# A change to a kernel

A Trainium2 kernel in Tile. Each change is traced through the code before it is run; then its result is given, and at the end why.

## The kernel

This version passes the check below. Parts that the changes do not touch are left out, as marked.

~~~python
from contextlib import ExitStack
import concourse.bass as bass
import concourse.tile as tile
from concourse import mybir
from concourse._compat import with_exitstack
from concourse.masks import make_identity
F32 = mybir.dt.float32
BF16 = mybir.dt.bfloat16
F16 = mybir.dt.float16
I32 = mybir.dt.int32
AF = mybir.ActivationFunctionType
OP = mybir.AluOpType
AX = mybir.AxisListType
P = 128
ALPHA = 0.2
EPS = 1e-5
TILES = 34
GT = 5
PITCH = 36
CHUNK = 18
RUN = 84
KC = 4
def bcast(ap, parts=P):
    return bass.AP(tensor=ap.tensor, offset=ap.offset, ap=[[0, parts], *[list(x) for x in ap.ap]])
@with_exitstack
def kernel_body(ctx: ExitStack, tc: tile.TileContext, x, src, dst, w_heads, b_heads, a_heads,
# ... lines 27 to 29 left out
    N, F = x.shape
    E = src.shape[0]
    H, D = b_heads.shape
    HD = H * D
    R1 = HD + H
    R2 = F + 1
    NE = w1.shape[0]
    KF = F // P
    KH = HD // P
    NB = -(-N // P)
    LAST = N - (NB - 1) * P
    EP = P - 1
    W = CHUNK * KC
    SEGS = -(-E // (EP * W))
    EC = SEGS * W
    FULL = E // EC
    REST = E - FULL * EC
    LO = 2 * W
    PG = 7
    assert P - 16 < FULL < EP and LO < REST and W * PG <= 512
    CAP = TILES * P
    PIT = PITCH * P
    SLOTS = NB * PIT
    assert 2 * NB <= P and RUN <= (PITCH - TILES - 1) * P
    CB = 7
    assert NB % CB == 0 and NB % PG == 0
    tiles = [TILES] * NB
    mean_tiles = (E - N) * LAST // N + LAST
    tiles[NB - 1] = min(TILES, -(-(mean_tiles + 256) // (P * GT)) * GT)
    RBL = 3
    NCH = -(-NB // RBL)
    ZROW = NB * P
    dram = ctx.enter_context(tc.tile_pool(name="dram", bufs=1, space=bass.MemoryType.DRAM))
    srt = dram.tile([2 * SLOTS + E + RUN, 1], F16, name="srt")
    srow = dram.tile([NB * PIT], BF16, name="srow")
    tab1 = dram.tile([NB * P + 1, R1], F32, name="tab1")
    ssrc1 = dram.tile([NB * P, H], F32, name="ssrc1")
    ssrc2 = dram.tile([NB * P, 1], F32, name="ssrc2")
    tab2 = dram.tile([NB * P + 1, R2], F32, name="tab2")
    const = ctx.enter_context(tc.tile_pool(name="const", bufs=1))
    banks = {}
    def psum_of(stage, es, **bufs):
        assert sum(bufs.values()) <= 8
        banks["pool"] = es.enter_context(tc.tile_pool(name=f"psum_{stage}", bufs=1, space=bass.MemoryType.PSUM))
        banks["bufs"] = bufs
    def bank(tag, name):
        return banks["pool"].tile([P, 512], F32, tag=tag, name=name, bufs=banks["bufs"][tag])
    ident = const.tile([P, P], F32, name="ident")
    make_identity(nc, ident)
    iota_n = const.tile([P, P], F32, name="iota_n")
    nc.gpsimd.iota(iota_n, pattern=[[1, P]], base=0, channel_multiplier=0, allow_small_or_imprecise_dtypes=True)
    iota_p = const.tile([P, 1], F32, name="iota_p")
    nc.gpsimd.iota(iota_p, pattern=[[0, 1]], base=0, channel_multiplier=1, allow_small_or_imprecise_dtypes=True)
    iota_e = const.tile([P, NE], F32, name="iota_e")
    nc.gpsimd.iota(iota_e, pattern=[[1, NE]], base=0, channel_multiplier=0, allow_small_or_imprecise_dtypes=True)
    zero = const.tile([1, R1], F32, name="zero")
    nc.vector.memset(zero, 0.0)
    nc.sync.dma_start(tab1[ZROW:, :], zero)
    nc.sync.dma_start(tab2[ZROW:, :], zero[:, :R2])
    dst_idx = [const.tile([P, RBL * PITCH], I32, name=f"dst_idx{c}") for c in range(NCH)]
    sloc = [const.tile([P, RBL * PITCH], F32, name=f"sloc{c}") for c in range(NCH)]
    over_i = const.tile([1, 1], I32, name="over_i")
    good = const.tile([P, 1], F32, name="good")
    far = const.tile([P, 2], I32, name="far")
    far_block = const.tile([P, 1], F32, name="far_block")
    far_good = const.tile([P, 1], F32, name="far_good")
    far_dst = const.tile([P, 1], I32, name="far_dst")
    far_src = const.tile([P, 1], I32, name="far_src")
    far_at = const.tile([P, NB], F32, name="far_at")
    s1 = const.tile([P, NB, H], F32, name="s1")
    s2 = const.tile([P, NB, 1], F32, name="s2")
    sel1 = const.tile([P, NB, 3, H], BF16, name="sel1")
    sel2 = const.tile([P, NB, 3, 1], BF16, name="sel2")
    def pieces(pool, to, of, k):
        left = pool.tile([P, NB, k], F32, name=f"left{k}")
        nc.vector.tensor_copy(to[:, :, 0, :], of)
        nc.vector.tensor_sub(left, of, to[:, :, 0, :])
        nc.vector.tensor_copy(to[:, :, 1, :], left)
        nc.vector.tensor_sub(left, left, to[:, :, 1, :])
        nc.vector.tensor_copy(to[:, :, 2, :], left)
    mid = ctx.enter_context(tc.tile_pool(name="mid_c", bufs=1))
    C2 = F + 2
    sort = ExitStack()
    psum_of("sort", sort, up=1, pos=1, run=1, pt=1, ph=2, pk=2)
    sp = sort.enter_context(tc.tile_pool(name="sort", bufs=1))
    sw = sort.enter_context(tc.tile_pool(name="sort_w", bufs=2))
    src_i = sp.tile([EP, EC], I32, name="src_i")
    dst_i = sp.tile([EP, EC], I32, name="dst_i")
    dig = sp.tile([EP, EC], F16, name="dig")
    kept = sp.tile([EP, 2, EC], F16, name="kept")
    tmp = sp.tile([EP, EC], I32, name="tmp")
    def load_edges(engine, to, of, lo, hi):
        rows = of[:FULL * EC].rearrange("(p c) -> p c", c=EC)
        for r0, r1 in ((0, P - 16), (P - 16, FULL)):
            engine.dma_start(to[r0:r1, lo:hi], rows[r0:r1, lo:hi])
        hi = min(hi, REST)
        engine.dma_start(to[FULL:FULL + 1, lo:hi], of[FULL * EC + lo:FULL * EC + hi].rearrange("(p c) -> p c", p=1))
    def blocks_of(lo, hi):
        nc.vector.tensor_single_scalar(tmp[:, lo:hi], src_i[:, lo:hi], 7, op=OP.logical_shift_right)
        if lo == 0:
            nc.vector.tensor_copy(dig[:, lo:hi], tmp[:, lo:hi])
        else:
            nc.scalar.copy(dig[:, lo:hi], tmp[:, lo:hi])
    def numbers_kept():
        nc.vector.tensor_scalar(src_i, src_i, P - 1, 3, op0=OP.bitwise_and, op1=OP.logical_shift_left)
        nc.vector.tensor_single_scalar(tmp, dst_i, 10, op=OP.logical_shift_right)
        nc.vector.scalar_tensor_tensor(kept[:, 0, :], src_i, 8.0, tmp, op0=OP.add, op1=OP.add)
        nc.vector.tensor_single_scalar(dst_i, dst_i, 1023, op=OP.bitwise_and)
        nc.scalar.copy(kept[:, 1, :], dst_i)
    block_no = sp.tile([EP, NB, KC], F16, name="block_no")
    place_no = sp.tile([EP, RUN, KC], F16, name="place_no")
    before = sp.tile([P, P], F16, name="before")
    eye = sp.tile([P, P], F16, name="eye")
    ones = sp.tile([P, P], F32, name="ones")
    none = sp.tile([P, NB * PITCH // 3], F16, name="none")
    B2 = 2 * NB
    whats = [sp.tile([EP, CHUNK * B2 + P - B2, KC], F16, name=f"what{i}") for i in range(2)]
    start = sp.tile([P, 1], F32, name="start")
    count = sp.tile([P, SEGS * KC], F16, name="count")
    end = sp.tile([P, 1 + SEGS * KC], F32, name="end")
    left = sp.tile([EP, EC], F16, name="left")
    seg = [{} for _ in range(SEGS)]
    def by_column(of, g):
        return of[:, g * W:(g + 1) * W].rearrange("p (j k) -> p j k", k=KC)
    def over(of, n):
        return of[:, :, None, :].to_broadcast([EP, CHUNK, n, KC])
    def each(of, n):
        return of[:, None, :, :].to_broadcast([EP, CHUNK, n, KC])
    def lefts(g0, g1):
        cols = slice(g0 * W, g1 * W)
        digs = dig[:, cols].rearrange("p (s j k) -> p s j k", j=CHUNK, k=KC)
        to = left[:, cols].rearrange("p (s j k) -> p s j k", j=CHUNK, k=KC)
        nc.vector.memset(left[:, cols], 0.0)
        for d in range(1, CHUNK):
            same = sw.tile([EP, 7, CHUNK - 1, KC], F16, name="same")[:, :g1 - g0, d - 1:, :]
            nc.vector.tensor_tensor(same, digs[:, :, d:, :], digs[:, :, :CHUNK - d, :], op=OP.is_equal)
            nc.vector.tensor_add(to[:, :, d:, :], to[:, :, d:, :], same)
    def rows_of_blocks(g):
        here = seg[g]["here"] = sw.tile([EP, CHUNK, NB, KC], F16, name="here", bufs=4)
        nc.vector.tensor_tensor(here, over(by_column(dig, g), NB), each(block_no, NB), op=OP.is_equal)
    def counts_before(g):
        here = seg[g]["here"]
        up_ps = bank("up", "up_ps")
        for j in range(CHUNK):
            nc.tensor.matmul(up_ps[:, :NB * KC], before[:EP, :], here[:, j].rearrange("p b k -> p (b k)"),
                             start=(j == 0), stop=(j == CHUNK - 1))
        up = seg[g]["up"] = sw.tile([P, NB, KC], F16, name="up", bufs=3)
        nc.scalar.copy(up.rearrange("p b k -> p (b k)"), up_ps[:, :NB * KC])
        for i in range(2):
            nc.sync.dma_start(count[i * NB:(i + 1) * NB, g * KC:(g + 1) * KC], up[EP:, :, :])
    def places_before(g):
        mine = seg[g]["mine"] = sw.tile([EP, CHUNK, NB, KC], F16, name="mine", bufs=2)
        nc.vector.tensor_mul(mine, seg[g]["here"], each(seg[g]["up"][:EP], NB))
    def places(g):
        mine = seg[g]["mine"]
        pos = seg[g]["pos"] = bank("pos", "pos")
        for b in range(0, NB, PG):
            nc.tensor.matmul(pos[:, :W * PG], eye[:EP, :], mine[:, :, b:b + PG, :], start=(b == 0), stop=(b == NB - PG))
    def both_sides(g):
        place = sw.tile([EP, W], F16, name="place")
        sums = sw.tile([EP, W], F32, name="sums")
# ... lines 191 to 194 left out
        slot = seg[g]["slot"] = sw.tile([EP, CHUNK, RUN, KC], F16, name="slot")
# ... lines 196 to 203 left out
        to = seg[g]["to"] = sw.tile([P, KC], I32, name="to", bufs=4)
        nc.vector.tensor_copy(to[:B2], end[:B2, c0:c0 + KC])
    def append(g):
        run_ps = bank("run", "run_ps")
        for k in range(KC):
            for j in range(CHUNK):
                nc.tensor.matmul(run_ps[:, k * RUN:(k + 1) * RUN], whats[g % 2][:, j * B2:j * B2 + P, k], seg[g]["slot"][:, j, :, k],
                                 start=(j == 0), stop=(j == CHUNK - 1))
        run = sw.tile([P, KC, RUN], F16, name="run", bufs=3)
        nc.scalar.copy(run[:B2].rearrange("p k r -> p (k r)"), run_ps[:B2, :KC * RUN])
        for k in range(KC):
            nc.gpsimd.indirect_dma_start(
                out=srt, out_offset=bass.IndirectOffsetOnAxis(ap=seg[g]["to"][:B2, k:k + 1], axis=0),
                in_=run[:B2, k, :], in_offset=None)
        seg[g] = None
    C1 = HD + 2 * H
    wt = sp.tile([P, KF, C1], F32, name="wt")
    bias = sp.tile([P, C1], F32, name="bias")
    BR = 65
    bias_b = sp.tile([P, C1], BF16, name="bias_b")
    bias3 = sp.tile([BR, C1], BF16, name="bias3")
    three = sp.tile([BR, P], BF16, name="three")
    a_s = [sp.tile([P, H, D], F32, name=f"a_{i}") for i in range(2)]
    chunks = {}
    blocks = {}
    def feature_weights():
        pr = sp.tile([P, H, D], F32, name="pr")
# ... lines 231 to 241 left out
    def load_x(c):
        xc = sw.tile([P, CB, F], F32, name="xc", bufs=2)
        c0 = c * CB
        full = min(CB, N // P - c0)
        if full < CB:
            nc.vector.memset(xc[:, full, :], 0.0)
            nc.sync.dma_start(xc[:LAST, full, :], x[(NB - 1) * P:, :])
        nc.sync.dma_start(xc[:, :full, :], x[c0 * P:(c0 + full) * P, :].rearrange("(b p) f -> p b f", p=P))
        chunks[c] = {"x": xc}
    def spread(c):
        st = sw.tile([P, CB, nc.vector.BN_STATS_DIM], F32, name="st")
        mv = chunks[c]["mv"] = sw.tile([P, CB, 2], F32, name="mv")
        for i in range(CB):
            nc.vector.bn_stats(st[:, i, :], chunks[c]["x"][:, i, :])
            nc.vector.bn_aggr(mv[:, i, :], st[:, i, :])
        rstd = chunks[c]["rstd"] = sw.tile([P, CB], F32, name="rstd")
        nc.vector.tensor_scalar_add(rstd, mv[:, :, 1], EPS)
        nc.scalar.activation(rstd, rstd, AF.Sqrt)
    def scales(c):
        rstd = chunks[c]["rstd"]
        nc.vector.reciprocal(rstd, rstd)
        shift = chunks[c]["shift"] = sw.tile([P, CB], F32, name="shift")
        nc.vector.scalar_tensor_tensor(shift, chunks[c]["mv"][:, :, 0], -1.0, rstd, op0=OP.mult, op1=OP.mult)
    def normed_x(b):
        c, i = chunks[b // CB], b % CB
        xn = blocks[b] = sw.tile([P, F], F32, name="xn", bufs=2)
        nc.scalar.activation(xn, c["x"][:, i, :], AF.Identity, scale=c["rstd"][:, i:i + 1], bias=c["shift"][:, i:i + 1])
    def turned_x(b):
        pt = bank("pt", "pt")
        for k in range(KF):
            nc.tensor.transpose(pt[:, k * P:(k + 1) * P], blocks[b][:, k * P:(k + 1) * P], ident)
        blocks[b] = pt
    def turned_copy(b):
        xt = sw.tile([P, KF, P], F32, name="xt", bufs=3)
        nc.scalar.copy(xt.rearrange("p k n -> p (k n)"), blocks[b][:, :F])
        blocks[b] = xt
    def products(b):
        ph = bank("ph", "ph")
        pk = bank("pk", "pk")
        for to, cols in ((ph, slice(0, HD)), (pk[:, :2 * H], slice(HD, C1))):
            for k in range(KF):
                nc.tensor.matmul(to, blocks[b][:, k, :], wt[:, k, cols], start=(k == 0), stop=False)
            nc.tensor.matmul(to, three, bias3[:, cols], start=False, stop=True)
        blocks[b] = ph, pk
    def table_rows(b):
        ph, pk = blocks.pop(b)
        row = sw.tile([P, C1], F32, name="row", bufs=2)
        nc.scalar.copy(row[:, HD:], pk[:, :2 * H])
        nc.scalar.copy(row[:, :HD], ph)
        nc.scalar.copy(s1[:, b, :], row[:, R1:])
        nc.sync.dma_start(tab1[b * P:(b + 1) * P, :], row[:, :R1])
    def tick(n):
        for stage, behind in ((table_rows, 4), (products, 3), (turned_copy, 2), (turned_x, 1), (normed_x, 0)):
            if 0 <= n - behind < NB:
                stage(n - behind)
        if (n + 3) % CB == 0 and n + 3 < NB:
            spread((n + 3) // CB)
        if (n + 1) % CB == 0 and n + 1 < NB:
            scales((n + 1) // CB)
            if (n + 1) // CB + 1 < NB // CB:
                load_x((n + 1) // CB + 1)
    gam = mid.tile([P, KH], F32, name="gam")
    bet = mid.tile([P, KH], F32, name="bet")
    wo = mid.tile([P, KH, C2], F32, name="wo")
    bo = mid.tile([P, C2], F32, name="bo")
    ao = sp.tile([P, 2, F], F32, name="ao")
    ones_m = sp.tile([P, P], F32, name="ones_m")
    def load_middle():
        with nc.allow_non_contiguous_dma(reason="a column of 128 features"):
            nc.sync.dma_start(gam, g_heads.rearrange("h d -> (h d)").rearrange("(k p) -> p k", p=P))
            nc.sync.dma_start(bet, beta_heads.rearrange("h d -> (h d)").rearrange("(k p) -> p k", p=P))
        nc.sync.dma_start(wo[:, :, :F], w_out.rearrange("(k p) n -> p k n", p=P))
        nc.sync.dma_start(bo[:, :F], bcast(b_out))
        nc.sync.dma_start(ao, bcast(a_out.rearrange("(s f) -> s f", s=2)))
    def middle_weights():
        pr = sp.tile([P, H, D], F32, name="pr").rearrange("p h d -> p (h d)")[:, :F]
        for i in range(2):
            for of in [wo[:, k, :] for k in range(KH)] + [bo]:
                nc.vector.scalar_tensor_tensor(pr, of[:, :F], 1.0, ao[:, 1 - i, :], op0=OP.mult, op1=OP.mult,
                                               accum_out=of[:, F + i:F + i + 1])
        pw = bank("ph", "pw")
        for k in range(KH):
            nc.tensor.matmul(pw[:, :C2], ones_m, wo[:, k, :], start=(k == 0), stop=(k == KH - 1))
        nc.vector.tensor_sub(bo, bo, pw[:, :C2])
    with tc.manual_schedule():
# ... lines 327 to 337 left out
        nc.gpsimd.iota(block_no, pattern=[[1, NB], [0, KC]], base=0, channel_multiplier=0,
                       allow_small_or_imprecise_dtypes=True)
        nc.gpsimd.iota(place_no, pattern=[[1, RUN], [0, KC]], base=0, channel_multiplier=0,
                       allow_small_or_imprecise_dtypes=True)
# ... lines 342 to 348 left out
        nc.vector.tensor_scalar(before, iota_n, iota_p, None, op0=OP.is_gt)
# ... lines 350 to 356 left out
        nc.vector.tensor_single_scalar(start, iota_p, float(NB), op=OP.is_ge)
        nc.vector.tensor_scalar_mul(start, start, float(SLOTS - NB * PIT))
        nc.vector.scalar_tensor_tensor(start, iota_p, float(PIT), start, op0=OP.mult, op1=OP.add)
        nc.vector.tensor_copy(end[:, :1], start)
        blocks_of(0, LO)
        stages = [(places_before, 2), (rows_of_blocks, 4), (append, 0), (counts_before, 3), (places, 2), (both_sides, 1)]
        FIRST = -4
# ... lines 364 to 379 left out
        most = sp.tile([P, 3], F32, name="most")
        cap = sp.tile([P, 1], F32, name="cap")
# ... lines 382 to 386 left out
        sums = sp.tile([P, 2, NB], F32, name="sums")
# ... lines 388 to 391 left out
        first = sp.tile([P, NB], F32, name="first")
# ... lines 393 to 395 left out
        own = sp.tile([P, NB], F32, name="own_far")
        nc.vector.tensor_scalar(own, up_to[:, NB:2 * NB], iota_p, None, op0=OP.is_gt)
        nc.vector.scalar_tensor_tensor(own, up_to[:, :NB], iota_p, own, op0=OP.is_le, op1=OP.mult)
        nc.vector.tensor_reduce(far_good, own, axis=AX.X, op=OP.add)
        at = sp.tile([P, 2], F32, name="at")
        picked = sp.tile([P, 2, NB], F32, name="picked")
        nc.vector.tensor_mul(picked[:, 0, :], own, first)
        nc.vector.tensor_mul(picked[:, 1, :], own, iota_n[:, :NB])
        nc.vector.tensor_reduce(at, picked, axis=AX.X, op=OP.add)
# ... lines 405 to 424 left out
    def read_back(pool, c):
        n = min(RBL, NB - c * RBL) * PITCH
        t0 = c * RBL * PIT
        got = pool.tile([P, 2, P], F16, name="got", bufs=2)
        for i in range(2):
            nc.sync.dma_start(got[:n, i, :], srt[i * SLOTS + t0:i * SLOTS + t0 + n * P, :].rearrange(
                "(t p) k -> t (p k)", p=P))
        yield
        num = pool.tile([P, P], I32, name="num")
        nc.vector.tensor_scalar_mul(num[:n], got[:n, 0, :], good[:n])
        own = pool.tile([P, P], I32, name="own")
        nc.vector.tensor_single_scalar(own[:n], num[:n], 3, op=OP.logical_shift_right)
        lf = pool.tile([P, P], F32, name="lf")
        nc.vector.tensor_scalar_add(lf[:n], own[:n], -1.0)
        nc.vector.tensor_single_scalar(num[:n], num[:n], 7, op=OP.bitwise_and)
        df = pool.tile([P, P], F32, name="df")
        nc.vector.scalar_tensor_tensor(df[:n], num[:n], 1024.0, got[:n, 1, :], op0=OP.mult, op1=OP.add)
        void = pool.tile([P, P], F32, name="void")
        nc.vector.tensor_single_scalar(void[:n], lf[:n], 0.0, op=OP.is_lt)
        nc.vector.scalar_tensor_tensor(df[:n], void[:n], float(2 * ZROW), df[:n], op0=OP.mult, op1=OP.add)
        nc.vector.tensor_scalar_min(df[:n], df[:n], float(ZROW))
        lb = pool.tile([P, P], BF16, name="lb", bufs=2)
        nc.vector.tensor_copy(lb[:n], lf[:n])
        pe = bank("mid", "pe")
        nc.tensor.transpose(pe[:, :n], df[:n, :], ident[:n, :n])
        nc.tensor.transpose(pe[:, P:P + n], lf[:n, :], ident[:n, :n])
        yield
        nc.sync.dma_start(srow[t0:t0 + n * P].rearrange("(t p) -> t p", p=P), lb[:n])
        nc.vector.tensor_copy(dst_idx[c][:, :n], pe[:, :n])
        nc.vector.tensor_copy(sloc[c][:, :n], pe[:, P:P + n])
    def read_far(pool):
        got = pool.tile([P, 2, 32], F16, name="got_far")
# ... lines 457 to 461 left out
        num = pool.tile([P, 2], I32, name="num_far")
# ... lines 463 to 465 left out
        f = pool.tile([P, 3], F32, name="f_far")
# ... lines 467 to 477 left out
    def edge_weights(pool, ee, sc):
        lr = pool.tile(list(sc.shape), F32, name="lr", bufs=2)
        nc.vector.scalar_tensor_tensor(lr, sc, ALPHA, sc, op0=OP.mult, op1=OP.max)
        nc.scalar.activation(ee, lr, AF.Exp, scale=-1.0)
    def edges(es, layer, table, sel, ssrc, k, width, block_done, more=None):
        row = width + k
        GB = 6 if k > 1 else 8
        RB = 6
        eb = es.enter_context(tc.tile_pool(name=f"edge_b{layer}", bufs=1))
        if k > 1:
            iota_ps = bank("iota", "iota_ps")
            nc.vector.tensor_copy(iota_ps[:, :P], iota_n)
        groups = [(b, g) for b in range(NB) for g in range(-(-tiles[b] // GT))]
        now = [{} for _ in groups]
        accs = {}
        def tile_of(n, name, shape, bufs, dtype=F32):
            now[n][name] = eb.tile(shape, dtype, name=name, bufs=bufs)
            return now[n][name]
        def where(n):
            b, g = groups[n]
            return b, b // RBL, (b % RBL) * PITCH + g * GT
        def size(n):
            b, g = groups[n]
            return min(GT, tiles[b] - g * GT)
        far_gt = eb.tile([P, row], F32, name="far_gt")
        far_ee = eb.tile([P, k], F32, name="far_ee")
        def far_messages():
# ... lines 505 to 507 left out
            ss = eb.tile([P, k], F32, name="far_ss")
# ... lines 509 to 516 left out
            nc.vector.tensor_add(ss, ss, far_gt[:, width:])
            edge_weights(eb, far_ee, ss)
            yield
            if k > 1:
                hv = far_gt[:, :width].rearrange("p (h d) -> p h d", h=k)
                nc.vector.tensor_mul(hv, hv, far_ee[:, :, None].to_broadcast([P, k, width // k]))
        def sources(n):
            b, g = groups[n]
            r0 = b * PIT + g * GT * P
            rb = tile_of(n, "rb", [P, GT * P], RB, BF16)
            nc.sync.dma_start(rb[:, :size(n) * P], bcast(srow[r0:r0 + size(n) * P]))
        def gather(n):
            b, c, t0 = where(n)
            gt = tile_of(n, "gt", [P, GT, row], GB)
            for j in range(size(n)):
                nc.gpsimd.indirect_dma_start(
                    out=gt[:, j, :], out_offset=None, in_=table,
                    in_offset=bass.IndirectOffsetOnAxis(ap=dst_idx[c][:, t0 + j:t0 + j + 1], axis=0))
        def one_hot(n):
            ot = tile_of(n, "ot", [P, GT * P], 3, BF16)
            cols = size(n) * P
            nc.vector.tensor_scalar(ot[:, :cols], now[n]["rb"][:, :cols], iota_p, None, op0=OP.is_equal)
        def source_sums(n):
            ot = now[n]["ot"]
            ps = now[n]["ps"] = bank("ps", "ps")
            for j in range(size(n)):
                nc.tensor.matmul(ps[:, j * 3 * k:(j + 1) * 3 * k], ot[:, j * P:(j + 1) * P],
                                 sel[:, groups[n][0]].rearrange("p t k -> p (t k)"), start=True, stop=True)
        def weigh(n):
            nt = size(n)
            ssum = eb.tile([P, GT, k], F32, name="ssum", bufs=2)[:, :nt]
            nc.vector.tensor_reduce(ssum, now[n]["ps"][:, :nt * 3 * k].rearrange("p (j t k) -> p j k t", j=nt, t=3),
                                    axis=AX.X, op=OP.add)
            nc.vector.tensor_add(ssum, ssum, now[n]["gt"][:, :nt, width:])
            if k > 1:
                ee = now[n]["ee"] = bank("ee", "ee")[:, :nt * k].rearrange("p (j k) -> p j k", j=nt)
            else:
                ee = tile_of(n, "ee", [P, GT, k], 3)[:, :nt]
            edge_weights(eb, ee, ssum)
        def messages(n):
            b, c, t0 = where(n)
            nt = size(n)
            gt, ee = now[n]["gt"][:, :nt], now[n]["ee"]
            hot = tile_of(n, "hot", [P, GT, P], 3)[:, :nt]
            sl = sloc[c][:, t0:t0 + nt]
            if k > 1:
                nc.vector.tensor_tensor(hot, iota_ps[:, None, :P].to_broadcast([P, nt, P]),
                                        sl[:, :, None].to_broadcast([P, nt, P]), op=OP.is_equal)
                msg = tile_of(n, "msg", [P, GT, width], 3)[:, :nt]
                nc.vector.tensor_mul(msg.rearrange("p j (h d) -> p j h d", h=k),
                                     gt[:, :, :width].rearrange("p j (h d) -> p j h d", h=k),
                                     ee[:, :, :, None].to_broadcast([P, nt, k, width // k]))
            else:
                now[n]["msg"] = gt
                for j in range(nt):
                    nc.vector.tensor_scalar(hot[:, j, :], iota_n, sl[:, j:j + 1], ee[:, j, :],
                                            op0=OP.is_equal, op1=OP.mult)
            if n + 1 == len(groups) or groups[n + 1][0] > b:
                far_hot = tile_of(n, "far_hot", [P, P], 2)
                nc.vector.tensor_scalar(far_hot, iota_n, far_at[:, b:b + 1], None if k > 1 else far_ee,
                                        op0=OP.is_equal, **({} if k > 1 else {"op1": OP.mult}))
        def add(n):
            b, g = groups[n]
            if g == 0:
                accs[b] = bank("acc", "acc")
            for j in range(size(n)):
                nc.tensor.matmul(accs[b][:, :width], now[n]["hot"][:, j, :], now[n]["msg"][:, j, :width],
                                 start=(g == 0 and j == 0), stop=False)
            last = "far_hot" in now[n]
            if last:
                nc.tensor.matmul(accs[b][:, :width], now[n]["far_hot"], far_gt[:, :width], start=False, stop=True)
            now[n] = None
            return b if last else None
        stages = [(weigh, 2), (messages, 1), (source_sums, 4), (add, 0), (one_hot, 5), (sources, 5 + RB), (gather, GB)]
        running = []
        t = -5 - RB
        with tc.manual_schedule():
            if layer == 1:
                for _ in read_back(eb, 0):
                    pass
                running.append((t, read_back(eb, 1)))
            running.append((-5, far_messages()))
            while t < len(groups) or running or (more and more(len(groups))):
                if layer == 1 and 0 <= t < len(groups) and t % (RBL * -(-TILES // GT)) == 0:
                    c = groups[t][0] // RBL + 2
                    if c < NCH:
                        running.append((t, read_back(eb, c)))
                for stage, ahead in stages:
                    if 0 <= t + ahead < len(groups):
                        b = stage(t + ahead)
                        if b is not None:
                            running.append((t + 2, block_done(b, accs.pop(b)[:, :width])))
                for of in list(running):
                    if of[0] <= t and next(of[1], True):
                        running.remove(of)
                if more and t < len(groups):
                    more()
                t += 1
    def every_edge(es, layer, table, ssrc, k, width):
        row = width + k
        rows = NB * P
        EP = 125
        EC = E // EP
        assert EP * EC == E
        gd = es.enter_context(tc.tile_pool(name=f"any_d{layer}", bufs=1, space=bass.MemoryType.DRAM))
        gc = es.enter_context(tc.tile_pool(name=f"any_c{layer}", bufs=1))
        gw = es.enter_context(tc.tile_pool(name=f"any_w{layer}", bufs=1))
        sums = gd.tile([rows + P, width], F32, name=f"sums{layer}")
        zeros = gc.tile([P, width], F32, name="zeros")
        nc.vector.memset(zeros, 0.0)
        for b in range(NB + 1):
            nc.sync.dma_start(sums[b * P:(b + 1) * P, :], zeros)
        lower = gc.tile([P, P], F32, name="lower")
        nc.vector.tensor_scalar(lower, iota_n, iota_p, None, op0=OP.is_lt)
        with tc.For_i(0, EC, 1) as i:
            si = gw.tile([EP, 1], I32, name="si")
            nc.sync.dma_start(si, src.rearrange("(p c) -> p c", p=EP)[:, bass.ds(i, 1)])
            di = gw.tile([EP, 1], I32, name="di")
            nc.sync.dma_start(di, dst.rearrange("(p c) -> p c", p=EP)[:, bass.ds(i, 1)])
            gt = gw.tile([EP, row], F32, name="gt_any")
            nc.gpsimd.indirect_dma_start(out=gt, out_offset=None, in_=table,
                                         in_offset=bass.IndirectOffsetOnAxis(ap=di, axis=0))
            sg = gw.tile([EP, k], F32, name="sg")
            nc.gpsimd.indirect_dma_start(out=sg, out_offset=None, in_=ssrc,
                                         in_offset=bass.IndirectOffsetOnAxis(ap=si, axis=0))
            nc.vector.tensor_add(sg, sg, gt[:, width:])
            ee = gw.tile([EP, k], F32, name="ee_any")
            edge_weights(gw, ee, sg)
            hv = gt[:, :width].rearrange("p (h d) -> p h d", h=k)
            nc.vector.tensor_mul(hv, hv, ee[:, :, None].to_broadcast([EP, k, width // k]))
            sf = gw.tile([EP, 1], F32, name="sf")
            nc.vector.tensor_copy(sf, si)
            wide = gw.tile([EP, P], F32, name="wide")
            nc.vector.tensor_copy(wide, sf.to_broadcast([EP, P]))
            pt = bank("pt", "pt_any")
            nc.tensor.transpose(pt[:, :EP], wide, ident[:EP, :EP])
            same = gw.tile([EP, EP], F32, name="same")
            nc.vector.tensor_scalar(same, pt[:EP, :EP], sf, None, op0=OP.is_equal)
            prev = gw.tile([EP, EP], F32, name="prev")
            nc.vector.tensor_mul(prev, same, lower[:EP, :EP])
            many = gw.tile([EP, 1], F32, name="many")
            nc.vector.tensor_reduce(many, prev, axis=AX.X, op=OP.max)
            to = gw.tile([EP, 1], F32, name="to")
            nc.vector.tensor_scalar(to, iota_p[:EP], float(rows), sf, op0=OP.add, op1=OP.subtract)
            nc.vector.scalar_tensor_tensor(to, to, many, sf, op0=OP.mult, op1=OP.add)
            ti = gw.tile([EP, 1], I32, name="ti")
            nc.vector.tensor_copy(ti, to)
            acc = bank("acc", "acc_any")
            nc.tensor.matmul(acc[:EP, :width], same, gt[:, :width], start=True, stop=True)
            old = gw.tile([EP, width], F32, name="old")
            nc.gpsimd.indirect_dma_start(out=old, out_offset=None, in_=sums,
                                         in_offset=bass.IndirectOffsetOnAxis(ap=ti, axis=0))
            nc.vector.tensor_add(old, old, acc[:EP, :width])
            nc.gpsimd.indirect_dma_start(out=sums, out_offset=bass.IndirectOffsetOnAxis(ap=ti, axis=0),
                                         in_=old, in_offset=None)
        return sums
    def middle(ms):
        mw = ms.enter_context(tc.tile_pool(name="mid_w", bufs=2))
        def block_done(b, acc):
            av = acc.rearrange("p (h d) -> p h d", h=H)
            mean = mw.tile([P, H], F32, name="mean")
            nc.vector.tensor_reduce(mean, av, axis=AX.X, op=OP.add)
            nc.vector.tensor_scalar_mul(mean, mean, 1.0 / D)
            hc = mw.tile([P, H, D], F32, name="hc")
            nc.vector.tensor_sub(hc, av, mean[:, :, None].to_broadcast([P, H, D]))
            sq = mw.tile([P, H, D], F32, name="sq")
            nc.scalar.activation(sq, hc, AF.Square)
            yield
            rs = mw.tile([P, H], F32, name="rs")
            nc.vector.tensor_reduce(rs, sq, axis=AX.X, op=OP.add)
            nc.vector.tensor_scalar(rs, rs, 1.0 / D, EPS, op0=OP.mult, op1=OP.add)
            nc.scalar.activation(rs, rs, AF.Sqrt)
            yield
            nc.vector.reciprocal(rs, rs)
            nc.vector.tensor_mul(hc, hc, rs[:, :, None].to_broadcast([P, H, D]))
            hf = hc.rearrange("p h d -> p (h d)")
            pt = bank("mid", "pt2")
            for k in range(KH):
                nc.tensor.transpose(pt[:, k * P:(k + 1) * P], hf[:, k * P:(k + 1) * P], ident)
            yield
            yield
            ht = mw.tile([P, KH, P], F32, name="ht")
            ex = mw.tile([P, KH, P], F32, name="ex")
            for k in range(KH):
                nc.scalar.activation(ht[:, k, :], pt[:, k * P:(k + 1) * P], AF.Relu, scale=gam[:, k:k + 1],
                                     bias=bet[:, k:k + 1])
                nc.scalar.activation(ex[:, k, :], pt[:, k * P:(k + 1) * P], AF.Exp, scale=gam[:, k:k + 1],
                                     bias=bet[:, k:k + 1])
            yield
            nc.vector.scalar_tensor_tensor(ht, ex, 1.0, ht, op0=OP.min, op1=OP.add)
            ph = bank("mid", "ph2")
            for k in range(KH):
                nc.tensor.matmul(ph[:, :C2], ht[:, k, :], wo[:, k, :], start=(k == 0), stop=(k == KH - 1))
            yield
            yield
            row = mw.tile([P, C2], F32, name="row2")
            nc.vector.tensor_add(row, ph[:, :C2], bo)
            nc.sync.dma_start(tab2[b * P:(b + 1) * P, :], row[:, :R2])
            with nc.allow_non_contiguous_dma(reason="one element of a node"):
                nc.sync.dma_start(ssrc2[b * P:(b + 1) * P, :], row[:, R2:])
            nc.vector.tensor_copy(s2[:, b, :], row[:, R2:])
        return block_done
    def tail(ts):
        BB = 4
        tp = ts.enter_context(tc.tile_pool(name="tok_c", bufs=1))
        tw = ts.enter_context(tc.tile_pool(name="tok_w", bufs=2))
        gam2 = tp.tile([P, F], F32, name="gam2")
        nc.scalar.dma_start(gam2, bcast(g_out))
        bet2 = tp.tile([P, F], F32, name="bet2")
        nc.scalar.dma_start(bet2, bcast(beta_out))
        rws = tp.tile([P, KF, NE], F32, name="rws")
        nc.scalar.dma_start(rws, router.rearrange("(k p) e -> p k e", p=P))
        w1s = tp.tile([P, NE, KF, F], F32, name="w1s")
        nc.scalar.dma_start(w1s, w1.rearrange("e (k p) n -> p e k n", p=P))
        b1s = tp.tile([P, NE, KF], F32, name="b1s")
        nc.scalar.dma_start(b1s, b1)
        b2s = tp.tile([NE, F], F32, name="b2s")
        nc.scalar.dma_start(b2s, b2)
        w2s = tp.tile([P, NE, KF, F], F32, name="w2s")
        for e in range(NE):
            nc.scalar.dma_start(w2s[:, e], w2[e].rearrange("(k p) n -> p k n", p=P))
        def load_x(c0):
            xq = tw.tile([P, BB, F], F32, name="xq", bufs=4)
            nb = min(BB, NB - c0)
            full = min(nb, N // P - c0)
            if full < nb:
                nc.vector.memset(xq[:, full, :], 0.0)
                nc.sync.dma_start(xq[:LAST, full, :], x[(NB - 1) * P:, :])
            if full:
                nc.sync.dma_start(xq[:, :full, :], x[c0 * P:(c0 + full) * P, :].rearrange("(b p) f -> p b f", p=P))
            return xq
        def scale_of(of):
            s6 = tw.tile([P, nc.vector.BN_STATS_DIM], F32, name="s6")
            m2 = tw.tile([P, 2], F32, name="m2")
            nc.vector.bn_stats(s6, of)
            nc.vector.bn_aggr(m2, s6)
            r = tw.tile([P, 1], F32, name="r")
            nc.vector.tensor_scalar_add(r, m2[:, 1:], EPS)
            nc.scalar.activation(r, r, AF.Sqrt)
            return m2, r
        def normed(to, of, m2, r):
            nc.vector.reciprocal(r, r)
            nc.vector.tensor_scalar(to, of, m2[:, 0:1], r, op0=OP.subtract, op1=OP.mult)
        state = {"next": load_x(0), "credit": 0.0}
        todo = []
        def block_done(b, acc):
            i = b % BB
            c0 = b - i
            nb = min(BB, NB - c0)
            if i == 0:
                while len(todo) > 1:
                    more(1)
                state["x"] = state["next"]
                if c0 + BB < NB:
                    state["next"] = load_x(c0 + BB)
                state["tokt"] = tw.tile([P, KF, BB * P], F32, name="tokt", bufs=3)
                state["logits"] = tw.tile([P, BB, NE], F32, name="logits", bufs=3)
            xq, tokt, logits = state["x"], state["tokt"], state["logits"]
            xc = xq[:, i, :]
            m2, r = scale_of(acc)
            yield
            hb = tw.tile([P, F], F32, name="hb")
            normed(hb, acc, m2, r)
            nc.vector.tensor_mul(hb, hb, gam2)
            nc.vector.tensor_add(hb, hb, bet2)
            ex = tw.tile([P, F], F32, name="ex2")
            nc.scalar.activation(ex, hb, AF.Exp)
            yield
            nc.vector.tensor_scalar(ex, ex, 1.0, -1.0, op0=OP.min, op1=OP.add)
            nc.vector.scalar_tensor_tensor(ex, hb, 0.0, ex, op0=OP.max, op1=OP.add)
            nc.vector.tensor_add(xc, xc, ex)
            m2, r = scale_of(xc)
            yield
            tok = tw.tile([P, F], F32, name="tok")
            normed(tok, xc, m2, r)
            nc.vector.tensor_add(xc, xc, tok)
            pt = bank("pt", "pt3")
            for k in range(KF):
                nc.tensor.transpose(pt[:, k * P:(k + 1) * P], tok[:, k * P:(k + 1) * P], ident)
            yield
            yield
            nc.scalar.copy(tokt[:, :, i * P:(i + 1) * P], pt[:, :F].rearrange("p (k n) -> p k n", k=KF))
            yield
            pl = bank("pt", "pl")
            for k in range(KF):
                nc.tensor.matmul(pl[:, :NE], tokt[:, k, i * P:(i + 1) * P], rws[:, k, :],
                                 start=(k == 0), stop=(k == KF - 1))
            yield
            yield
            nc.vector.tensor_copy(logits[:, i, :], pl[:, :NE])
            if i == nb - 1:
                comb = tw.tile([P, BB, NE], F32, name="comb", bufs=3)
                yield from routes(logits[:, :nb, :], nb, comb[:, :nb])
                todo.append(experts(c0, nb, xq, tokt, comb))
        def routes(logits, nb, comb):
            def over_experts(v):
                return v[:, :, None].to_broadcast([P, nb, NE])
            def scratch(name, *dims):
                return tw.tile([P, BB, *dims], F32, name=name)[:, :nb]
# ... lines 816 to 849 left out
        def experts(c0, nb, xq, tokt, comb):
            W = nb * P
            pairs = [(i, min(i + 2, nb)) for i in range(0, nb, 2)]
            ct = tw.tile([NE, BB * P], F32, name="ct")
            def combine():
                pc = bank("ffn", "pc")
                for i in range(nb):
                    nc.tensor.transpose(pc[:NE, i * P:(i + 1) * P], comb[:, i, :], ident)
                return lambda: nc.vector.tensor_copy(ct[:, :W], pc[:NE, :W])
            def biases(lo, hi):
                pb2 = bank("ffn", "pb2")
                for i in range(lo, hi):
                    nc.tensor.matmul(pb2[:, (i - lo) * F:(i - lo + 1) * F], ct[:, i * P:(i + 1) * P], b2s,
                                     start=True, stop=True)
                return lambda: nc.vector.tensor_add(
                    xq[:, lo:hi, :], xq[:, lo:hi, :], pb2[:, :(hi - lo) * F].rearrange("p (i f) -> p i f", f=F))
            def inner(e, f, h1):
                ph = bank("ffn", "ph3")
                for k in range(KF):
                    nc.tensor.matmul(ph[:, :W], w1s[:, e, k, f * P:(f + 1) * P], tokt[:, k, :W],
                                     start=(k == 0), stop=(k == KF - 1))
                return lambda: nc.scalar.activation(h1[:, f, :W], ph[:, :W], AF.Gelu, bias=b1s[:, e, f:f + 1])
            def outer(e, lo, hi, h1):
                py = bank("ffn", "py")
                for i in range(lo, hi):
                    for k in range(KF):
                        nc.tensor.matmul(py[:, (i - lo) * F:(i - lo + 1) * F], h1[:, k, i * P:(i + 1) * P],
                                         w2s[:, e, k, :], start=(k == 0), stop=(k == KF - 1))
                def take():
                    for i in range(lo, hi):
                        nc.vector.scalar_tensor_tensor(xq[:, i, :], py[:, (i - lo) * F:(i - lo + 1) * F],
                                                       comb[:, i, e:e + 1], xq[:, i, :], op0=OP.mult, op1=OP.add)
                return take
            def all_steps():
                yield combine()
                h1s = {}
                for e in range(NE + 1):
                    if e < NE:
                        h1s[e] = tw.tile([P, KF, BB * P], F32, name="h1")
                        for f in range(KF):
                            yield inner(e, f, h1s[e])
                    for lo, hi in pairs:
                        if e == 0:
                            yield biases(lo, hi)
                        else:
                            yield outer(e - 1, lo, hi, h1s[e - 1])
            behind = []
            todo_steps = all_steps()
            while True:
                if len(behind) > 1:
                    behind.pop(0)()
                take = next(todo_steps, None)
                if take is None:
                    break
                behind.append(take)
                yield True
            for take in behind:
                take()
                yield True
# ... lines 909 to 911 left out
            if nb:
                nc.sync.dma_start(out[c0 * P:(c0 + nb) * P, :].rearrange("(b p) f -> p b f", p=P), xq[:, :nb, :])
        def more(steps=None):
            if steps is None:
                state["credit"] = min(state["credit"] + 1.5, 2.0)
                steps = int(state["credit"])
                state["credit"] -= steps
            some = bool(todo)
            while todo and steps:
                if next(todo[0], None):
                    steps -= 1
                else:
                    todo.pop(0)
            return some
        return block_done, more
    with ExitStack() as es:
        psum_of("first", es, acc=2, ps=2, ee=2, mid=1, iota=1)
        edges(es, 1, tab1, sel1, ssrc1, H, HD, middle(es))
        pieces(es.enter_context(tc.tile_pool(name="sel2", bufs=1)), sel2, s2, 1)
    with ExitStack() as es:
        psum_of("second", es, acc=2, ps=2, ffn=3, pt=1)
        done, more = tail(es)
        edges(es, 2, tab2, sel2, ssrc2, 1, F, done, more)
    with tc.If(nc.values_load(over_i[:1, :1], min_val=0, max_val=1) > 0):
        with ExitStack() as es:
            psum_of("first_any", es, acc=2, pt=2, mid=1)
            sums = every_edge(es, 1, tab1, ssrc1, H, HD)
            done = middle(es)
            bw = es.enter_context(tc.tile_pool(name="back", bufs=2))
            for b in range(NB):
                got = bw.tile([P, HD], F32, name="got")
                nc.sync.dma_start(got, sums[b * P:(b + 1) * P, :])
                for _ in done(b, got):
                    pass
        with ExitStack() as es:
            psum_of("second_any", es, acc=1, pt=2, ffn=3)
            sums = every_edge(es, 2, tab2, ssrc2, 1, F)
            done, more = tail(es)
            bw = es.enter_context(tc.tile_pool(name="back2", bufs=2))
            for b in range(NB):
                got = bw.tile([P, F], F32, name="got2")
                nc.sync.dma_start(got, sums[b * P:(b + 1) * P, :])
                for _ in done(b, got):
                    pass
                more(NE * 64)
def kernel(**inputs):
# ... lines 958 to 961 left out
    H, D, F = a["L0_gnn_W_heads"].shape
    NE = a["L0_ffn_b1"].shape[0]
# ... lines 964 to 985 left out
    for name, v in laid.items():
        v = np.ascontiguousarray(v)
        arrays[f"in_{name}_dram"] = v
        args.append(nc.dram_tensor(f"in_{name}_dram", v.shape, mybir.dt.from_np(v.dtype), kind="ExternalInput").ap())
    args.append(nc.dram_tensor("out_dram", a["x"].shape, F32, kind="ExternalOutput").ap())
# ... lines 991 to 995 left out
~~~

## The check

Each version is built for the chip and then run in the instruction-level simulator with its race detector on. The run must end, and the outputs must be finite and agree with the reference within bounds. A version can fail by a data race, a semaphore race, a deadlock, NaN or inf, wrong values, a read of memory that it has not written, or a refusal by the build. The simulator fills memory that was never written with NaN and refuses most reads of bytes that still belong to an earlier tile. Tile gives a tile its slot at its first write; tiles of one tag take their slots in the order in which the code first writes them, while other ready work may be reordered; a deadlock over slots is found when the kernel is built. The race detector takes semaphore waits and drains, with what follows from them, as order. Queue order serves between TensorE's matmuls and transposes, except in the row-tile case below; on another engine it does not order a compute instruction's write after an earlier compute instruction's read, whatever the distance. It also counts as data races, when nothing orders them, two engines on one PSUM bank and 32-partition quadrant, reads included; two matmuls from different row tiles of one tiling mode into one bank and quadrant; and two Pool instructions in which different Q7 cores both read or both write the same 16 partitions, the cores being counted from each operand's start partition. A wait on an engine's compute instruction covers its earlier compute instructions. Most reads of SBUF or PSUM bytes last written under another tensor's name are refused, padding included.

## Change 1, to the kernel above

~~~diff
--- before.py
+++ after.py
@@ -8,6 +8,7 @@
 BF16 = mybir.dt.bfloat16
 F16 = mybir.dt.float16
 I32 = mybir.dt.int32
+U8 = mybir.dt.uint8
 AF = mybir.ActivationFunctionType
 OP = mybir.AluOpType
 AX = mybir.AxisListType
@@ -61,7 +62,7 @@
     ZROW = NB * P
     dram = ctx.enter_context(tc.tile_pool(name="dram", bufs=1, space=bass.MemoryType.DRAM))
     srt = dram.tile([2 * SLOTS + E + RUN, 1], F16, name="srt")
-    srow = dram.tile([NB * PIT], BF16, name="srow")
+    srow = dram.tile([NB * PIT], U8, name="srow")
     tab1 = dram.tile([NB * P + 1, R1], F32, name="tab1")
     ssrc1 = dram.tile([NB * P, H], F32, name="ssrc1")
     ssrc2 = dram.tile([NB * P, 1], F32, name="ssrc2")
@@ -80,6 +81,8 @@
     nc.gpsimd.iota(iota_n, pattern=[[1, P]], base=0, channel_multiplier=0, allow_small_or_imprecise_dtypes=True)
     iota_p = const.tile([P, 1], F32, name="iota_p")
     nc.gpsimd.iota(iota_p, pattern=[[0, 1]], base=0, channel_multiplier=1, allow_small_or_imprecise_dtypes=True)
+    iota_p1 = const.tile([P, 1], F32, name="iota_p1")
+    nc.gpsimd.iota(iota_p1, pattern=[[0, 1]], base=1, channel_multiplier=1, allow_small_or_imprecise_dtypes=True)
     iota_e = const.tile([P, NE], F32, name="iota_e")
     nc.gpsimd.iota(iota_e, pattern=[[1, NE]], base=0, channel_multiplier=0, allow_small_or_imprecise_dtypes=True)
     zero = const.tile([1, R1], F32, name="zero")
@@ -97,9 +100,7 @@
     far_src = const.tile([P, 1], I32, name="far_src")
     far_at = const.tile([P, NB], F32, name="far_at")
     s1 = const.tile([P, NB, H], F32, name="s1")
-    s2 = const.tile([P, NB, 1], F32, name="s2")
     sel1 = const.tile([P, NB, 3, H], BF16, name="sel1")
-    sel2 = const.tile([P, NB, 3, 1], BF16, name="sel2")
     def pieces(pool, to, of, k):
         left = pool.tile([P, NB, k], F32, name=f"left{k}")
         nc.vector.tensor_copy(to[:, :, 0, :], of)
@@ -443,8 +444,8 @@
         nc.vector.tensor_single_scalar(void[:n], lf[:n], 0.0, op=OP.is_lt)
         nc.vector.scalar_tensor_tensor(df[:n], void[:n], float(2 * ZROW), df[:n], op0=OP.mult, op1=OP.add)
         nc.vector.tensor_scalar_min(df[:n], df[:n], float(ZROW))
-        lb = pool.tile([P, P], BF16, name="lb", bufs=2)
-        nc.vector.tensor_copy(lb[:n], lf[:n])
+        lb = pool.tile([P, P], U8, name="lb", bufs=2)
+        nc.vector.tensor_copy(lb[:n], own[:n])
         pe = bank("mid", "pe")
         nc.tensor.transpose(pe[:, :n], df[:n, :], ident[:n, :n])
         nc.tensor.transpose(pe[:, P:P + n], lf[:n, :], ident[:n, :n])
@@ -484,9 +485,8 @@
         GB = 6 if k > 1 else 8
         RB = 6
         eb = es.enter_context(tc.tile_pool(name=f"edge_b{layer}", bufs=1))
-        if k > 1:
-            iota_ps = bank("iota", "iota_ps")
-            nc.vector.tensor_copy(iota_ps[:, :P], iota_n)
+        iota_ps = bank("iota", "iota_ps")
+        nc.vector.tensor_copy(iota_ps[:, :P], iota_n)
         groups = [(b, g) for b in range(NB) for g in range(-(-tiles[b] // GT))]
         now = [{} for _ in groups]
         accs = {}
@@ -520,10 +520,16 @@
             if k > 1:
                 hv = far_gt[:, :width].rearrange("p (h d) -> p h d", h=k)
                 nc.vector.tensor_mul(hv, hv, far_ee[:, :, None].to_broadcast([P, k, width // k]))
+        scores = {}
+        def block_scores(n):
+            b = groups[n][0]
+            if b not in scores:
+                scores[b] = eb.tile([P, P], F32, name="scores", bufs=3)
+                nc.sync.dma_start(scores[b], bcast(ssrc[b * P:(b + 1) * P, :].rearrange("n k -> (n k)")))
         def sources(n):
             b, g = groups[n]
             r0 = b * PIT + g * GT * P
-            rb = tile_of(n, "rb", [P, GT * P], RB, BF16)
+            rb = tile_of(n, "rb", [P, GT * P], RB, U8)
             nc.sync.dma_start(rb[:, :size(n) * P], bcast(srow[r0:r0 + size(n) * P]))
         def gather(n):
             b, c, t0 = where(n)
@@ -535,18 +541,31 @@
         def one_hot(n):
             ot = tile_of(n, "ot", [P, GT * P], 3, BF16)
             cols = size(n) * P
-            nc.vector.tensor_scalar(ot[:, :cols], now[n]["rb"][:, :cols], iota_p, None, op0=OP.is_equal)
+            nc.vector.tensor_scalar(ot[:, :cols], now[n]["rb"][:, :cols], iota_p1, None, op0=OP.is_equal)
         def source_sums(n):
             ot = now[n]["ot"]
             ps = now[n]["ps"] = bank("ps", "ps")
             for j in range(size(n)):
                 nc.tensor.matmul(ps[:, j * 3 * k:(j + 1) * 3 * k], ot[:, j * P:(j + 1) * P],
                                  sel[:, groups[n][0]].rearrange("p t k -> p (t k)"), start=True, stop=True)
+        def hots(n):
+            b, c, t0 = where(n)
+            nt = size(n)
+            hot = tile_of(n, "hot", [P, GT, P], 3 if k > 1 else 6)[:, :nt]
+            nc.vector.tensor_tensor(hot, iota_ps[:, None, :P].to_broadcast([P, nt, P]),
+                                    sloc[c][:, t0:t0 + nt, None].to_broadcast([P, nt, P]), op=OP.is_equal)
+            return hot
         def weigh(n):
             nt = size(n)
             ssum = eb.tile([P, GT, k], F32, name="ssum", bufs=2)[:, :nt]
-            nc.vector.tensor_reduce(ssum, now[n]["ps"][:, :nt * 3 * k].rearrange("p (j t k) -> p j k t", j=nt, t=3),
-                                    axis=AX.X, op=OP.add)
+            if k > 1:
+                nc.vector.tensor_reduce(ssum, now[n]["ps"][:, :nt * 3 * k].rearrange("p (j t k) -> p j k t", j=nt, t=3),
+                                        axis=AX.X, op=OP.add)
+            else:
+                left = eb.tile([P, P], F32, name="left_out", bufs=2)
+                for j in range(nt):
+                    nc.vector.scalar_tensor_tensor(left, now[n]["hot"][:, j, :], 1.0, scores[groups[n][0]],
+                                                   op0=OP.mult, op1=OP.mult, accum_out=ssum[:, j, :])
             nc.vector.tensor_add(ssum, ssum, now[n]["gt"][:, :nt, width:])
             if k > 1:
                 ee = now[n]["ee"] = bank("ee", "ee")[:, :nt * k].rearrange("p (j k) -> p j k", j=nt)
@@ -557,20 +576,16 @@
             b, c, t0 = where(n)
             nt = size(n)
             gt, ee = now[n]["gt"][:, :nt], now[n]["ee"]
-            hot = tile_of(n, "hot", [P, GT, P], 3)[:, :nt]
-            sl = sloc[c][:, t0:t0 + nt]
             if k > 1:
-                nc.vector.tensor_tensor(hot, iota_ps[:, None, :P].to_broadcast([P, nt, P]),
-                                        sl[:, :, None].to_broadcast([P, nt, P]), op=OP.is_equal)
+                hots(n)
                 msg = tile_of(n, "msg", [P, GT, width], 3)[:, :nt]
                 nc.vector.tensor_mul(msg.rearrange("p j (h d) -> p j h d", h=k),
                                      gt[:, :, :width].rearrange("p j (h d) -> p j h d", h=k),
                                      ee[:, :, :, None].to_broadcast([P, nt, k, width // k]))
             else:
                 now[n]["msg"] = gt
-                for j in range(nt):
-                    nc.vector.tensor_scalar(hot[:, j, :], iota_n, sl[:, j:j + 1], ee[:, j, :],
-                                            op0=OP.is_equal, op1=OP.mult)
+                hot = now[n]["hot"][:, :nt]
+                nc.vector.tensor_mul(hot, hot, ee[:, :nt].to_broadcast([P, nt, P]))
             if n + 1 == len(groups) or groups[n + 1][0] > b:
                 far_hot = tile_of(n, "far_hot", [P, P], 2)
                 nc.vector.tensor_scalar(far_hot, iota_n, far_at[:, b:b + 1], None if k > 1 else far_ee,
@@ -588,8 +603,10 @@
             now[n] = None
             return b if last else None
         stages = [(weigh, 2), (messages, 1), (source_sums, 4), (add, 0), (one_hot, 5), (sources, 5 + RB), (gather, GB)]
+        if k == 1:
+            stages = [(weigh, 2), (messages, 1), (add, 0), (hots, 3), (block_scores, 12), (gather, GB)]
         running = []
-        t = -5 - RB
+        t = -5 - RB if k > 1 else -12
         with tc.manual_schedule():
             if layer == 1:
                 for _ in read_back(eb, 0):
@@ -604,7 +621,7 @@
                 for stage, ahead in stages:
                     if 0 <= t + ahead < len(groups):
                         b = stage(t + ahead)
-                        if b is not None:
+                        if stage == add and b is not None:
                             running.append((t + 2, block_done(b, accs.pop(b)[:, :width])))
                 for of in list(running):
                     if of[0] <= t and next(of[1], True):
@@ -714,7 +731,6 @@
             nc.sync.dma_start(tab2[b * P:(b + 1) * P, :], row[:, :R2])
             with nc.allow_non_contiguous_dma(reason="one element of a node"):
                 nc.sync.dma_start(ssrc2[b * P:(b + 1) * P, :], row[:, R2:])
-            nc.vector.tensor_copy(s2[:, b, :], row[:, R2:])
         return block_done
     def tail(ts):
         BB = 4
@@ -896,7 +912,7 @@
             behind = []
             todo_steps = all_steps()
             while True:
-                if len(behind) > 1:
+                if len(behind) > min(len(pairs), 2):
                     behind.pop(0)()
                 take = next(todo_steps, None)
                 if take is None:
@@ -927,11 +943,10 @@
     with ExitStack() as es:
         psum_of("first", es, acc=2, ps=2, ee=2, mid=1, iota=1)
         edges(es, 1, tab1, sel1, ssrc1, H, HD, middle(es))
-        pieces(es.enter_context(tc.tile_pool(name="sel2", bufs=1)), sel2, s2, 1)
     with ExitStack() as es:
-        psum_of("second", es, acc=2, ps=2, ffn=3, pt=1)
+        psum_of("second", es, acc=2, iota=1, ffn=4, pt=1)
         done, more = tail(es)
-        edges(es, 2, tab2, sel2, ssrc2, 1, F, done, more)
+        edges(es, 2, tab2, None, ssrc2, 1, F, done, more)
     with tc.If(nc.values_load(over_i[:1, :1], min_val=0, max_val=1) > 0):
         with ExitStack() as es:
             psum_of("first_any", es, acc=2, pt=2, mid=1)
@@ -944,7 +959,7 @@
                 for _ in done(b, got):
                     pass
         with ExitStack() as es:
-            psum_of("second_any", es, acc=1, pt=2, ffn=3)
+            psum_of("second_any", es, acc=1, pt=2, ffn=4)
             sums = every_edge(es, 2, tab2, ssrc2, 1, F)
             done, more = tail(es)
             bw = es.enter_context(tc.tile_pool(name="back2", bufs=2))
~~~

### Trace

1. The diff in order.
 - `U8` is added. `srow`, `lb` and `rb` become uint8.
 - `iota_p1` is a new constant, base 1. `s2` and `sel2` go.
 - `lb` copies `own` instead of `lf`.
 - `iota_ps` is built in both layers.
 - `block_scores` is new: tag `scores`, [P,P] F32, 3 slots, read from `ssrc`.
 - `one_hot` compares with `iota_p1`.
 - `hots` is new: tag `hot`, 3 or 6 slots.
 - `weigh` for k=1 uses `left_out` and `accum_out`; `messages` for k=1 scales `hot` in place.
 - For k=1 the stage list and first `t` change; the `block_done` trigger is tied to `add`.
 - The `s2` copy and `pieces` for it go. The `behind` limit becomes `min(len(pairs), 2)`.
 - PSUM tags become acc 2, iota 1, ffn 4, pt 1, and in the fallback acc 1, pt 2, ffn 4.

2. uint8 range. `kept[:, 0]` is `(src & 127) << 3`, plus 8, plus `dst >> 10`. Its shift by 3 gives local number + 1, so `own` is 1..128 for an edge and 0 for a void slot. Both fit a byte. `lf` is `own - 1`, and its -1 would not fit, but `lf` stays F32. `iota_p1` holds 1..128, so partition p matches `own = p + 1`, the former match of `lf` with p; a void 0 matches nothing. `own` is written before `lb` and nothing rewrites it between.

3. Byte transfers. `srow[t0:t0 + n*P]` receives `lb[:n]` with both sides U8, so the sync queue makes no cast, which the Trainium skill's DMA page reserves for the GpSimd queue. `rb` is U8 as well. The comparison runs on VectorE, from SBUF to a BF16 tile in SBUF; its 1-byte start address may lie anywhere. The operands are legal.

4. PSUM counts. Second: 2+1+4+1 = 8, which meets `<= 8`. Fallback: 1+2+4 = 7. Does any k=1 stage still ask for `ps`? `source_sums` is absent from the k=1 list and `weigh` reads `ps` only under `k > 1`. `iota_ps` is written and read by VectorE only, in a bank of its own, so it meets no matmul there. `hots` has one PSUM input (`iota_ps`) and one SBUF input (`sloc`), which keeps to the limit of one PSUM tensor input.

5. SBUF in layer 2. `hot` grows by 3×2560 = 7680 bytes, `scores` adds 1536, `left_out` 1024. `rb` (7680) and `ot` (3840) disappear. The net is -1280, besides the removed constants; `iota_p1` is tiny. Space does not grow.

6. `hot` lifetimes, k=1. At trip t the order is weigh(t+2), messages(t+1), add(t), hots(t+3). At t=-3 `hots(0)` writes; at t=-2 weigh(0) reads; at t=-1 messages(0) scales; at t=0 add(0) multiplies. In the middle, t=100, hots(103) takes the slot of 97, whose add was at t=97. At the end, the bounds test stops `hots` while add drains to the last group. Weigh sees the unscaled one-hot, since messages comes one trip later. `now[n]["hot"]` is the whole tile and messages slices `:nt`, so a short last group reads only written tiles.

7. `scores`. With TILES=34 and GT=5 every block but the last has 7 groups. Block b is loaded at t=7b-12 and last read by weigh at t=7b+4 at the latest. Block b+3 reuses the slot from t=7b+9, after all those reads in program order. First trip: t=-12, n=0, so every block is loaded before its first weigh at 7b-2. Every n is visited, so no key is missing.

8. Who writes `ssrc2`? `middle` still has `nc.sync.dma_start(ssrc2[b * P:(b + 1) * P, :], row[:, R2:])` for each b, with R2=F+1 and C2=F+2, one column. The layer 1 loop runs until `running` is empty, so all blocks are written. The DMA reads a [128,1] slice flattened to 128 contiguous floats and repeated over partitions. A repeated source is allowed. Is the order real? The AP keeps `tensor=ap.tensor`, as `srow` reads do, and Tile tracks the tile's accesses and adds the completion wait.

9. Values of the sum. `hot[edge, node] * scores[node]` summed over nodes gives the score of the edge's own node, in F32 without the three-piece split. Void rows sum to 0 and have a zero `hot`. Padding nodes of the last block come from `acc` zero, with EPS in `rs`, hence finite; no 0×NaN appears. `accum_out` with `mult, mult` is the form `middle_weights` uses to sum into an unwritten column, so `ssum` needs no clearing. Each of the nt columns is written before `tensor_add`. Both inputs start at partition 0, so there is no quadrant mismatch.

10. Stage return. `hots` returns an AP; without `stage == add` this would reach the line that starts a `block_done`. The new test closes it. The far edges start at -5 and are ready well before messages(0) at -1 for blocks that need `far_ee` only at their last group, t≥5. The yields of `far_messages` are partly left out, but their timing is not altered. The removed `s2` has no remaining printed reader.

11. `behind` with two pairs. Steps: 0 combine, 1 and 2 inner(0), 3 and 4 biases, 5 and 6 inner(1), 7 and 8 outer(0), taking KF=2. Does `biases` read `ct` too early? Before step 3 the list has 3 entries, 3>2, so combine's take is emitted. Before step 7 takes up to 4 are out, covering 1 and 2. Tightest is e=NE: outer(NE-1) is step s, inner(NE-1, 1) is s-3, and takes through s-3 are out. Exactly enough. With one pair, inner is s-2 and limit 1 gives takes through s-2; again enough.

12. KF=1 would leave combine's take behind at step 2. F is not printed; a pair fills `2*F` of a 512-column bank and the code loops over KF, which suggests F=256. This stays a small residual risk.

13. ffn slots. At step n takes through n-3 are out; the bank of n-4 is therefore free in program order with 4 slots. `h1` for e first writes in inner(e,0)'s take, at or after step s+3 is reached, while outer(e-2) ended at s-1, so 2 slots suffice and no cycle forms.

14. Weighing. The riskiest new access is the `scores` broadcast from `ssrc2`, closed by the remaining `ssrc2` DMA in `middle` and Tile's wait on it; next is the deeper `behind`, closed by `min(len(pairs), 2)`. No fault was found, so a pass is forecast, with F's size the main doubt.

Verdict before the run: it passes the check (chance of passing: 87 in 100).

### Result

The version passed the check. It also gave the right result on a Trainium2 chip.

## Why change 1 passed

A near version read memory that it had not written, or went out of bounds:

~~~text
RuntimeError: Attempt to read data for sbuf tensor h1_38597 (id: 6342) accessed memory that's potentially conflicting with
  - h1_38571 (line 904, id: 6340)
~~~

From that version to this one:

~~~diff
--- before.py
+++ after.py
@@ -913,5 +913,5 @@
             todo_steps = all_steps()
             while True:
-                if len(behind) > 2:
+                if len(behind) > min(len(pairs), 2):
                     behind.pop(0)()
                 take = next(todo_steps, None)
~~~

The easiest place to break is the lag between a matmul and its `take`. `inner` fills `h1` only in its `take`, the `AF.Gelu` activation, while `outer` reads `h1` as soon as it is issued. With one pair, the steps just before the last `outer(NE - 1)`, at s, are `outer(NE - 2)` at s-1 and `inner(NE - 1, KF - 1)` at s-2. Under `len(behind) > 2`, only s-3 is popped before s, so the last `f` of `h1` is not yet written. Its slot still holds an older `h1`, since `tw` has two buffers. The message says so: a read of `h1_38597` conflicts with `h1_38571`, the same name. `if len(behind) > min(len(pairs), 2):` gives limit 1 there, and s-2 is popped first. With two pairs the two `outer(NE - 2)` steps put that `inner` at s-3, which limit 2 pops. The rule comes from the code and the message: a tile must be written in program order before it is read. The message names only the tiles, but `BB = 4` gives a chunk one or two pairs, and the changed line differs only for one pair, so the failing chunk was a one-pair one. The near version on a chip: not run.

The trace in hindsight. The forecast was right. Step 11 decided it: it tested both pair counts at `e = NE` and found s-3 against limit 2 and s-2 against limit 1. One false step: step 13 says "at or after step s+3 is reached" and "takes through n-3 are out" without a condition; that holds for two pairs, and with one pair it is s+2 and n-2. Its conclusion on four `ffn` banks and two `h1` slots still holds. Step 14 ranks the `scores` broadcast above the lag, though the near version broke on the lag. Step 12's doubt about `KF = 1` rested on the unprinted F; the pass settles it for the shapes tested. Step 10 rested partly on left-out lines of `far_messages`.

To carry over. When a software pipeline defers the instruction that writes a tile, count the steps between that write and the first read for the shortest tail chunk and the last loop trip, where fewer steps lie between them, and compare with the lag allowed.
